# A change to a kernel

A Trainium2 kernel in raw Bass. Each change is traced through the code before it is run; then its result is given, and at the end why.

## The inputs

From the reference program:

~~~python
kernel_name = 'mk_flamingo_gated_d4_seqx_r4_6a131f'
~~~

The reference program's inputs, by name, type and shape:

~~~text
x: float32 [16, 256, 256]
ctx_1024: float32 [16, 256, 256]
mask_BxS2_bk1: bool [16, 256]
g_xattn: float32 [4]
g_ffn: float32 [4]
L0_xattn_Wq: float32 [256, 256]
L0_xattn_Wk: float32 [256, 256]
L0_xattn_Wv: float32 [256, 256]
L0_xattn_Wo: float32 [256, 256]
L0_xattn_lambda_q1: float32 [8]
L0_xattn_lambda_k1: float32 [8]
L0_xattn_lambda_q2: float32 [8]
L0_xattn_lambda_k2: float32 [8]
L0_xattn_subln_w: float32 [16]
L0_ffn_cn_w1: float32 [256, 256]
L0_ffn_cn_b1: float32 [256]
L0_ffn_cn_w2: float32 [256, 128]
L0_ffn_cn_b2: float32 [128]
L0_ffn_cn_w3: float32 [128, 64]
L0_ffn_cn_b3: float32 [64]
L0_ffn_cn_w4: float32 [64, 1]
L0_ffn_cn_b4: float32 [1]
L0_ffn_gc_w1: float32 [256, 128]
L0_ffn_gc_b1: float32 [128]
L0_ffn_gc_w2: float32 [128, 64]
L0_ffn_gc_b2: float32 [64]
L0_ffn_gc_w3: float32 [64, 1]
L0_ffn_gc_b3: float32 [1]
L0_ffn_adaptive_range: float32 [1]
L1_xattn_Wq: float32 [256, 512]
L1_xattn_Wkv: float32 [256, 1024]
L1_xattn_Wo: float32 [512, 256]
L1_xattn_ln_x_g: float32 [256]
L1_xattn_ln_x_b: float32 [256]
L1_xattn_ln_l_g: float32 [256]
L1_xattn_ln_l_b: float32 [256]
L1_xattn_ln_o_g: float32 [256]
L1_xattn_ln_o_b: float32 [256]
L1_ffn_router_w: float32 [256, 8]
L1_ffn_router_b: float32 [8]
L1_ffn_routed_w1: float32 [8, 256, 128]
L1_ffn_routed_w3: float32 [8, 256, 128]
L1_ffn_routed_w2: float32 [8, 128, 256]
L1_ffn_shared_w1: float32 [2, 256, 128]
L1_ffn_shared_w3: float32 [2, 256, 128]
L1_ffn_shared_w2: float32 [2, 128, 256]
L2_xattn_Wq: float32 [256, 256]
L2_xattn_bq: float32 [256]
L2_xattn_Wk: float32 [256, 256]
L2_xattn_bk: float32 [256]
L2_xattn_Wv: float32 [256, 256]
L2_xattn_bv: float32 [256]
L2_xattn_Wo: float32 [256, 256]
L2_xattn_bo: float32 [256]
L2_ffn_q_w: float32 [256, 256]
L2_ffn_q_b: float32 [256]
L2_ffn_k_w: float32 [256, 128]
L2_ffn_k_b: float32 [128]
L2_ffn_v_w: float32 [256, 128]
L2_ffn_v_b: float32 [128]
L2_ffn_o_w: float32 [256, 256]
L2_ffn_o_b: float32 [256]
L2_ffn_router_w: float32 [256, 8]
L2_ffn_router_b: float32 [8]
L2_ffn_w1: float32 [8, 256, 512]
L2_ffn_b1: float32 [8, 512]
L2_ffn_w2: float32 [8, 512, 256]
L2_ffn_b2: float32 [8, 256]
L3_xattn_Wq: float32 [256, 256]
L3_xattn_bq: float32 [256]
L3_xattn_Wk: float32 [256, 256]
L3_xattn_bk: float32 [256]
L3_xattn_Wv: float32 [256, 256]
L3_xattn_bv: float32 [256]
L3_ffn_w1: float32 [1024, 256]
L3_ffn_b1: float32 [1024]
L3_ffn_w2: float32 [256, 1024]
L3_ffn_b2: float32 [256]
~~~

## The kernel

This version passes the check below. Parts that the changes do not touch are left out, as marked.

~~~python
from contextlib import ExitStack
import numpy as np
import concourse.bass as bass
from concourse import mybir
P = 128
BATCH, T, D = 16, 256, 256
SLOTS = 2
PASSES = BATCH // SLOTS
TT = T // P
FC = D // P
EPS = 1e-5
LAMBDA_INIT = 0.8 - 0.6 * float(np.exp(-0.3 * 12))
L1_HEADS, L1_DIM = 8, 64
L1_KEYS = 2 * T
KT = L1_KEYS // P
MOE1, MOE1_ROUTED, MOE1_COLS = 10, 8, 2 * 128 + 2 * 128 + 256
MOE2, MOE2_COLS = 8, 2 * 512 + 4 * 256
STREAM_COLS = 2 * MOE2_COLS
RING1, RING2 = STREAM_COLS // MOE1_COLS, 2
EXPS = 2
RSQRT_MAGIC = float(0x5F3759DF)
MASKED = 3.0e38
ALU = mybir.AluOpType
ACT = mybir.ActivationFunctionType
AX_X = mybir.AxisListType.X
# ... lines 26 to 33 left out
RESIDENT = [
# ... lines 35 to 48 left out
RESIDENT_COLS = sum(n for _, n in RESIDENT)
STAGE = [("sel8q", 256), ("sel8k", 256), ("sel16q", 256), ("sel16k", 256), ("sel1", 1024), ("f3_w2", 2048)]
STAGE_COLS = sum(n for _, n in STAGE)
class HeadPlan:
    def __init__(self, name, heads, dim, v_of, group):
        self.name, self.heads, self.dim, self.v_of = name, heads, dim, v_of
        self.rows = group
        self.per_chunk = P // group if group else 0
        self.per_unit = 2 if group else 1
        self.units = heads // self.per_unit
        self.chunks = heads // self.per_chunk if group else 0
        self.shifts = self.chunks // 4 if group else 1
        self.units_per_item = 4 // self.per_unit if group else 1
        self.items = self.units // self.units_per_item
        self.backs = self.items // 4
    def place(self, h):
        return h // self.per_chunk, self.rows * (h % self.per_chunk)
    def item_starts(self, u):
        return u % self.units_per_item == 0
    def item_ends(self, u):
        return u % self.units_per_item == self.units_per_item - 1
# ... lines 70 to 72 left out
F2 = HeadPlan("f2", 16, 8, lambda h: h, 32)
PLANS = {a.name: a for a in (L0, L1, L2, F2)}
AUG8, AUG16 = 24, 56
SIGNALS = {
# ... lines 77 to 81 left out
    "s_mx": ("l0.max", "l1.max", "l2.max", "f2.max", "l3.max"), "s_qaug": ("l0.shift", "l2.shift", "f2.shift"),
    "s_mT": ("l1.shift", "l3.shift"), "s_P": ("l0.exp", "l1.exp", "l2.exp", "f2.exp"), "s_P3": ("l3.exp",),
    "s_pv": ("l0.pv", "l1.pv", "l2.pv", "f2.pv"), "s_back": ("l0.back", "l1.back", "l2.back", "f2.back"),
    "s_o": ("l0.norm",), "s_aT": ("l0.oT", "l1.oT", "l2.oT", "f2.oT"),
    "s_xadd": ("l0.out", "l1.out", "f1.down", "l2.out", "f2.down", "f2.b2", "l3.pv", "f3.out"),
    "s_gm": ("f0.mean",), "s_gw": ("f0.g3",), "s_g": ("f0.g1", "f0.g2", "f0.g3"), "s_hid": ("f0.h1", "f0.h2", "f0.h3"),
    "s_tht": ("f0.t",), "s_cur": ("f0.turn",), "s_cT": ("f0.cT",),
    "s_kvT": ("l1.cT", "l1.xT"), "s_qz": ("l1.q",), "s_k1": ("l1.kc", "l1.kl"), "s_v1": ("l1.vc", "l1.vl"),
    "s_lg": ("f1.lg", "f2.lg"), "s_top": ("f1.lg", "f2.lg"), "s_act": ("f1.gate", "f2.gate"), "s_silu": ("f1.up",),
    "s_up1": ("f1.up",), "s_gelu2": ("f2.up",), "s_up2": ("f2.up",), "s_w2hi": ("f2.w",), "s_w2": ("f2.w",), "s_xs": ("f2.xs",), "s_gt": ("f2.gate",), "s_cTr": ("f2.cTr",), "s_mla": ("f2.mla",),
    "s_qk3": ("l3.k", "l3.q"), "s_v3": ("l3.v",), "s_hq": ("f3.h",), "s_xfin": ("f3.out",),
}
READ = {
    "ctxT": "s_ctxT", **{n: "s_xnT" for n in SIGNALS["s_xnT"]}, **{n: "s_lo" for n in SIGNALS["s_lo"]},
    "l0.v": "s_v", "l2.v": "s_v", "f2.v": "s_v", **{n: "s_ksp" for n in SIGNALS["s_ksp"]}, **{n: "s_qsp" for n in SIGNALS["s_qsp"]},
    **{n: "s_mx" for n in SIGNALS["s_mx"]}, **{n: "s_qaug" for n in SIGNALS["s_qaug"]}, "l1.shift": "s_mT", "l3.shift": "s_mT",
    **{n: "s_P" for n in SIGNALS["s_P"]}, "l3.exp": "s_P3", **{n: "s_back" for n in SIGNALS["s_back"]},
    **{n: "s_aT" for n in SIGNALS["s_aT"]}, **{n: "s_xadd" for n in SIGNALS["s_xadd"]}, "f0.g1": "s_g", "f0.g2": "s_g", "f0.g3": "s_g",
    "f0.h1": "s_hid", "f0.h2": "s_hid", "f0.h3": "s_hid", "f0.t": "s_tht", "f0.cT": "s_cT", "l1.cT": "s_kvT", "l1.xT": "s_kvT",
# ... lines 101 to 104 left out
def steps_of(s, *names):
    return [(n.split(":")[0], s, int(n.split(":")[1]) if ":" in n else 0) for n in names]
def scores(plan, s):
    n = plan.name
    return [(n + ".max", s, u) for u in range(plan.units)] + [(n + ".shift", s, c) for c in range(plan.shifts)]
def values(plan, s):
    n, steps, backs = plan.name, [], 0
    for u in range(plan.units + 1):
        if u < plan.units:
            steps.append((n + ".exp", s, u))
        if u:
            steps.append((n + ".pv", s, u - 1))
        if u > 1 and (u - 1) // plan.units_per_item // 4 > backs:
            steps.append((n + ".back", s, backs))
            backs += 1
    return steps + [(n + ".back", s, k) for k in range(backs, plan.backs)]
def experts(n, s, count):
    return [(f"{n}.{what}", s, e) for e in range(count) for what in ("up", "down")]
def slot_steps(s):
    cycles = [(f"f0.{n}", s, c) for c in (1, 2) for n in ("cT", "h1", "h2", "h3", "t", "turn")]
    return (
        steps_of(s, "l0.ln", "l0.xT", "l0.q", "l0.qs:0", "l0.qs:1") + scores(L0, s) + values(L0, s)
        + steps_of(s, "l1.init", "l0.norm", "l0.oT", "l0.out", "f0.ln", "f0.xT", "f0.mean", "f0.h1:0", "f0.g1", "f0.h2:0", "f0.g2",
                   "f0.h3:0", "f0.g3", "f0.t:0", "f0.turn:0") + cycles
        + steps_of(s, "f0.add", "l1.ln", "l1.xT", "l1.q", "l1.kl", "l1.vl") + scores(L1, s) + values(L1, s)
        + steps_of(s, "l2.init", "l1.oT", "l1.out", "f1.ln", "f1.xT", "f1.lg", "f1.gate") + experts("f1", s, MOE1)
        + steps_of(s, "l2.ln", "l2.xT", "l2.bias", "l2.q", "l2.qs:0", "l2.qs:1") + scores(L2, s) + values(L2, s)
        + steps_of(s, "f2.init", "l2.oT", "l2.out", "f2.ln", "f2.xT", "f2.hs", "f2.k", "f2.v", "f2.ks:0", "f2.ks:1",
                   "f2.q", "f2.qs:0", "f2.qs:1") + scores(F2, s) + values(F2, s)
        + steps_of(s, "l3.init", "f2.oT", "f2.mla", "f2.xs", "f2.lg", "f2.gate", "f2.cTr", "f2.b2") + experts("f2", s, MOE2)
        + steps_of(s, "l3.ln", "l3.xT", "l3.q", "l3.max", "l3.shift", "l3.exp", "l3.pv", "f3.ln", "f3.xT", "f3.h:0", "f3.h:1",
                   "f3.out"))
def context_steps(s):
    lists = [
        steps_of(s, "l0.init", "ctxT", "l0.k", "l0.v", "l0.ks:0", "l0.ks:1"),
        steps_of(s, "l1.cln", "l1.cT", "l1.kc", "l1.vc"),
        steps_of(s, "l2.k", "l2.v", "l2.ks:0", "l2.ks:1"),
        steps_of(s, "l3.k", "l3.v"),
    ]
    if s == 0:
        lists.append([("f2.w", s, e) for e in range(MOE2)])
    return lists
ORDER = (
    "1017110167107000007007000006000700060660660006000600060600000660060660600600606060006000600666066066"
    "6666066066666066666606666066600026602600000200060660066020068008668666668600000606060600606600606060"
    "6060600000666066606600606006660600606066066066660660660606666606060600660609603660663606066006606063"
    "0066006063066906000609009060600006066066060060606060600006000060060660660666660606006006606066006006"
    "600600006666606066006060606006606006000600606605660666666066060666064666060605A666066506065060650606"
    "506005606056A0660660406660606006600066060060"
)
def in_order():
    lists = [iter(steps) for s in range(SLOTS) for steps in (slot_steps(s), *context_steps(s))]
    return [next(lists[int(n, 16)]) for n in ORDER]
SCHEDULE = in_order()
def numbered(steps):
    return {step: n + 1 for n, step in enumerate(steps)}
def steps_named(*names):
    return [step for step in SCHEDULE if step[0] in names]
COUNT = {sem: numbered(steps_named(*names)) for sem, names in SIGNALS.items()}
COUNT["s_mp"] = numbered([x for x in SCHEDULE if x[0].endswith(".shift") and x[2] == 0])
COUNT["s_oT"] = numbered([x for x in SCHEDULE if x[0].endswith(".pv") and x[0] != "l3.pv" and PLANS[x[0][:2]].item_ends(x[2])])
ITEM = numbered([x for x in SCHEDULE if x[0].endswith(".pv") and x[0] != "l3.pv" and PLANS[x[0][:2]].item_starts(x[2])])
UNIT_STEPS = steps_named(*READ)
UNIT = numbered(UNIT_STEPS)
BEFORE = {"l1": L0, "l2": L1, "f2": L2, "l3": F2}
def build(nc, x_in, ctx_in, mask_in, resident_in, stage_in, moe1_in, moe2_in, out):
    with ExitStack() as ctx:
        def sb(name, shape, dt=F32):
            return ctx.enter_context(nc.sbuf_tensor(name, shape, dt))
        def sem(name):
            return ctx.enter_context(nc.semaphore(name))
# ... lines 176 to 180 left out
        def mat(name, k):
            return W_[name].rearrange("p (k n) -> p k n", k=k)
# ... lines 183 to 192 left out
        def over(name, shape):
            return nc.alloc_sbuf_tensor_at(name, shape, F32R, offset=nc.sbuf_base - int(np.prod(shape[1:])) * 4)
        stream = sb("stream", [P, STREAM_COLS])
        stream_lo = over("stream_lo", [P, STREAM_COLS])
# ... lines 197 to 207 left out
        def per_slot(name, shape, dt=F32):
            return [sb(f"{name}{s}", shape, dt) for s in range(SLOTS)]
        def shared(name, shape, dt, name2, shape2):
            first, second = [], []
            for s in range(SLOTS):
                first.append(sb(f"{name}{s}", shape, dt))
                n = int(np.prod(shape[1:])) * 4
                second.append(nc.alloc_sbuf_tensor_at(f"{name2}{s}", shape2, F32, offset=nc.sbuf_base - n))
            return first, second
# ... lines 217 to 224 left out
        qsp, qz = shared("qsp", [P, 8, T], F32R, "qz", [P, L1_HEADS, T])
        ksp, k1 = shared("ksp", [P, 8, T], F32R, "k1", [P, 4, L1_KEYS])
        va = per_slot("va", [P, KT * L1_HEADS * (L1_DIM + 1)])
# ... lines 228 to 234 left out
        mT = per_slot("mT", [P, T], BF16)
        gate = per_slot("gate", [P, TT, 8])
        rms = per_slot("rms", [P, 32])
        gsm = per_slot("gsm", [P, 64])
        b2q, b2h = W_["f3_b2"], tmp[:, 0:D // 2].bitcast(F16)
        l1g, l1b, l2bo = W_["lno_g"], W_["lno_b"], W_["l2_bo"]
        wbank = [ctx.enter_context(nc.psum_tensor(f"w{i}", [P, 1024], F32)) for i in range(3)]
        obank = [ctx.enter_context(nc.psum_tensor(f"o{i}", [P, 512], F32)) for i in range(2)]
        s_res = sem("s_res")
        s_stage = sem("s_stage")
        s_setup = sem("s_setup")
        s_setup_act = sem("s_setup_act")
        s_pass_end = sem("s_pass_end")
        s_go = sem("s_go")
        s_out = sem("s_out")
        S = {n: sem(n) for n in (*COUNT, "s_wfull", "s_dve", "s_pool", "s_x0", "s_x1", "s_cx0", "s_cx1",
                                 *(f"s_moe1_{n}" for n in range(RING1)), *(f"s_moe2_{n}" for n in range(RING2)))}
        s_x, s_cx = [S["s_x0"], S["s_x1"]], [S["s_cx0"], S["s_cx1"]]
        def after(name, step, s, u=0):
            return S[name], COUNT[name][step, s, u]
        def full(eng, step, s, u=0):
            eng.wait_ge(S["s_wfull"], UNIT[step, s, u])
            return wbank[(UNIT[step, s, u] - 1) % 3]
        def by_heads(plan, s):
            return va[s][:, 0:1024].rearrange("p (k h d) -> p k h d", k=TT, h=16)
        def by_heads1(s):
            return va[s][:, :].rearrange("p (k h d) -> p k h d", k=KT, h=L1_HEADS)
        def tokens(buf, chunks=FC):
            return buf[:, 0:TT * chunks * P].rearrange("p (t c) -> p t c", t=TT)
        def spread_views(plan, buf, w, j):
            c = plan.shifts
            to = buf[:, 0:4 * c, :].rearrange("p (c j b) t -> p c j b t", c=c, j=2)[:, :, j]
            frm = w[:, :].rearrange("p (b c t) -> p c b t", b=2, c=2)[:, 0:c]
            return to, frm
        def expert1(e):
            w = stream[:, e % RING1 * MOE1_COLS:(e % RING1 + 1) * MOE1_COLS]
            return (w[:, 0:256].rearrange("p (k n) -> p k n", k=FC), w[:, 256:512].rearrange("p (k n) -> p k n", k=FC),
                    w[:, 512:768].rearrange("p (k n) -> p k n", k=1))
        def expert2(e):
            cols = slice(e % RING2 * MOE2_COLS, (e % RING2 + 1) * MOE2_COLS)
            return ksp[e % RING2][:, :, :].rearrange("p a t -> p (a t)"), stream_lo[:, cols], stream[:, cols]
        def first_and_second(w):
            return w[:, 0:1024].rearrange("p (k n) -> p k n", k=FC), w[:, 1024:2048].rearrange("p (k n) -> p k n", k=4)
        block = ctx.enter_context(nc.Block())
        def pass_end(eng, i):
            eng.drain().then_inc(s_pass_end, 1)
            eng.wait_ge(s_go, i + 1)
        @block.tensor
        def _(pe):
            ident = W_["ident"]
            def take(step, s, u=0):
                n = UNIT[step, s, u] - 1
                if n >= 3:
                    last = UNIT_STEPS[n - 3]
                    pe.wait_ge(*after(READ[last[0]], *last))
                return wbank[n % 3]
            def filled(mm):
                mm.then_inc(S["s_wfull"], 1)
            def transpose_tokens(w, n_chunks, cols_of):
                for c in range(n_chunks):
                    for tt in range(TT):
                        mm = pe.transpose(w[:, c * T + tt * P:c * T + tt * P + P], cols_of(tt, c), ident)
                return mm
            def transpose_features(w, src, n_chunks=FC):
                return transpose_tokens(w, n_chunks, lambda tt, c: src[:, tt, c * P:(c + 1) * P])
            def by_features(w, weight, act, m0, ms, col0=0):
                for j in range(ms):
                    for k in range(FC):
                        mm = pe.matmul(w[:, col0 + j * T:col0 + j * T + T],
                                       weight[:, k, (m0 + j) * P:(m0 + j + 1) * P], act[:, k, :],
                                       start=(k == 0), stop=(k == FC - 1))
                return mm
            def by_tokens(w, act, weight, n, kc, tiles=TT, stride=None):
                for tt in range(tiles):
                    o = tt * (stride or n)
                    for k in range(kc):
                        mm = pe.matmul(w[:, o:o + n], act[:, k, tt * P:(tt + 1) * P], weight[:, k, :],
                                       start=(k == 0), stop=(k == kc - 1))
                return mm
# ... lines 314 to 412 left out
            def values_by_exps(plan, s, u):
# ... lines 414 to 418 left out
                if u == 0:
                    if plan is L1:
                        pe.wait_ge(*after("s_v1", "l1.vc", s))
                    pe.wait_ge(*(after("s_v1", "l1.vl", s) if plan is L1 else after("s_v", st + ".v", s)))
                pe.wait_ge(*after("s_P", st + ".exp", s, u))
                o = obank[i % 2]
                if plan is L1:
# ... lines 426 to 437 left out
            def back(plan, s, k):
                w = take(plan.name + ".back", s, k)
                pe.wait_ge(*after("s_oT", plan.name + ".pv", s, (4 * k + 4) * plan.units_per_item - 1))
                m = L1_DIM + 1 if plan is L1 else P
                for i in range(4):
                    for tt in range(TT):
                        mm = pe.transpose(w[:, i * T + tt * P:i * T + tt * P + m],
                                          oth[s][0:m, i, tt * P:(tt + 1) * P], ident[0:m, 0:m])
                filled(mm)
# ... lines 447 to 491 left out
            def ffn_1(what, s, e):
                w1, w3, w2 = expert1(e)
                w = take("f1." + what, s, e)
                if what == "lg":
                    pe.wait_ge(*after("s_xnT", "f1.xT", s))
                    filled(by_tokens(w, xnT[s], mat("r1_w", FC), 8, FC))
                elif what == "up":
# ... lines 499 to 501 left out
                else:
                    pe.wait_ge(*after("s_up1", "f1.up", s, e))
                    filled(by_tokens(w, oth[s][:, 1:2, :], w2, D, 1))
            def ffn_2(what, s, e):
# ... lines 506 to 511 left out
                elif what == "lg":
                    pe.wait_ge(*after("s_mla", "f2.mla", s))
                    mm = by_tokens(w, xnT[s], mat("r2_w", FC), 8, FC)
                elif what == "cTr":
                    pe.wait_ge(*after("s_gt", "f2.gate", s))
                    for tt in range(TT):
                        mm = pe.transpose(w[0:8, tt * P:(tt + 1) * P], gate[s][:, tt, :], ident)
                elif what == "b2":
                    pe.wait_ge(*after("s_cTr", "f2.cTr", s))
                    for tt in range(TT):
                        mm = pe.matmul(w[:, tt * D:(tt + 1) * D], kvT[s][0:8, 1, tt * P:(tt + 1) * P], W_["f2_b2"][0:8, :],
                                       start=True, stop=True)
                elif what == "up":
                    pe.wait_ge(*after("s_w2", "f2.w", 0, e))
                    pe.wait_ge(*after("s_xs", "f2.xs", s))
                    hi, lo = (first_and_second(p)[0] for p in expert2(e)[0:2])
                    xhi, xlo = qsp[s][:, 4:6, :], qsp[s][:, 6:8, :]
                    for j in range(4):
                        parts = [(wt, a, k) for wt, a in ((hi, xhi), (lo, xhi), (hi, xlo)) for k in range(FC)]
                        for n, (wt, a, k) in enumerate(parts):
                            mm = pe.matmul(w[:, j * T:(j + 1) * T], wt[:, k, j * P:(j + 1) * P], a[:, k, :],
                                           start=(n == 0), stop=(n == len(parts) - 1))
                else:
                    pe.wait_ge(*after("s_up2", "f2.up", s, e))
                    hi, lo = (first_and_second(p)[1] for p in expert2(e)[0:2])
                    for tt in range(TT):
                        parts = [(a, wt, k) for a, wt in ((ob_hi[s], hi), (oth_lo[s], hi), (ob_hi[s], lo)) for k in range(4)]
                        for n, (a, wt, k) in enumerate(parts):
                            mm = pe.matmul(w[:, tt * D:(tt + 1) * D], a[:, k, tt * P:(tt + 1) * P], wt[:, k, :],
                                           start=(n == 0), stop=(n == len(parts) - 1))
                filled(mm)
            def layer_3(what, s):
# ... lines 544 to 565 left out
                else:
                    pe.wait_ge(*after("s_P3", "l3.exp", s))
                    pe.wait_ge(*after("s_v3", "l3.v", s))
                    v3 = va[s][:, 0:TT * (D + 1)].rearrange("p (k n) -> p k n", k=TT)
                    mm = by_tokens(w, oth[s][:, 0:2, :], v3, D + 1, TT, stride=512)
                filled(mm)
            def ffn_3(what, s, c):
                w = take("f3." + what, s, c)
                if what == "h":
                    pe.wait_ge(*after("s_xnT", "f3.xT", s))
                    filled(by_features(w, mat("f3_w1", FC), xnT[s], 4 * c, 4))
                else:
                    pe.wait_ge(*after("s_hq", "f3.h", s, 1))
                    hq = ob[s][:, 0:512].bitcast(FP8).rearrange("p (m t) -> p m t", m=8)
                    filled(by_tokens(w, hq, w2q, D, 8))
# ... lines 581 to 617 left out
        def _(act):
            act.wait_ge(s_res, 16)
            for j, (name, a) in enumerate((("g_x", 0), ("g_f", 4))):
                act.activation(tg[:, a:a + 4], W_[name], ACT.Tanh).then_inc(s_setup_act, 1)
            act.wait_ge(s_setup, 2)
            act.activation(nlam[:, 2:4], nlam[:, 0:2], ACT.Exp).then_inc(s_setup_act, 1)
            act.wait_ge(s_setup, 3)
            def evac(out_ap, in_ap, sig):
                act.activation(out_ap, in_ap, ACT.Copy).then_inc(S[sig], 1)
            def chunks_of(w, n=FC):
                return w[:, 0:n * T].rearrange("p (c t) -> p c t", c=n)
            def biased(dst, w, bias, n, func=ACT.Identity, **more):
                for c in range(n):
                    h = act.activation(dst[:, c, :], w[:, c * T:(c + 1) * T], func, bias=bias[:, c:c + 1], **more)
                return h
# ... lines 633 to 658 left out
            def exps(plan, s, u):
                w = full(act, plan.name + ".exp", s, u)
                n = COUNT["s_P"][plan.name + ".exp", s, u] - 1
                if n >= EXPS:
                    act.wait_ge(S["s_pv"], n - EXPS + 1)
                scale = {"l0": 8 ** -0.5, "l1": 1.0 / L1_DIM, "l2": 0.25, "f2": 8 ** -0.5}[plan.name]
                act.activation(pt[:, n % EXPS, :], w[:, :], ACT.Exp, scale=scale).then_inc(S["s_P"], 1)
            def keep_item(plan, s, u):
                i = u // plan.units_per_item
                if i >= 4:
                    full(act, plan.name + ".back", s, i // 4 - 1)
                act.wait_ge(*after("s_pv", plan.name + ".pv", s, u))
                m = L1_DIM + 1 if plan is L1 else P
                bank = obank[(COUNT["s_oT"][plan.name + ".pv", s, u] - 1) % 2]
                evac(oth[s][0:m, i % 4, :], bank[0:m, 0:T], "s_oT")
            with act.Fori(0, PASSES) as it:
                for step, s, u in SCHEDULE:
# ... lines 676 to 697 left out
                    elif step == "f0.g3":
                        act.wait_ge(*after("s_g", "f0.g2", s))
                        act.activation(qz[s][0:64, 4, 0:P], onesf[0:64, :], ACT.Copy, scale=gsm[s][0:64, 3:4]).then_inc(S["s_gw"], 1)
                        w = full(act, step, s)
                        act.activation(gsm[s][:, 4:5], w[:, 0:1], ACT.Tanh, scale=0.5, bias=halfb[:, 1:2]).then_inc(S["s_g"], 1)
# ... lines 703 to 737 left out
                    elif step == "f1.gate":
                        act.wait_ge(*after("s_top", "f1.lg", s))
                        act.activation(gsm[s][:, 4:6], gsm[s][:, 2:4], ACT.Tanh, scale=0.5).then_inc(S["s_act"], 1)
                    elif step == "f1.up":
                        w = full(act, step, s, u)
                        act.activation(oth[s][:, 0, :], w[:, 0:T], ACT.Silu).then_inc(S["s_silu"], 1)
                    elif step == "f2.mla":
                        biased(xnT[s], full(act, step, s), W_["f2_ob"], FC).then_inc(S["s_mla"], 1)
                    elif step == "f2.gate":
                        act.wait_ge(*after("s_top", "f2.lg", s))
# ... lines 748 to 751 left out
                    elif step == "f2.up":
                        biased(oth[s], full(act, step, s, u), W_["f2_b1"][:, 4 * u:4 * u + 4], 4, ACT.Gelu).then_inc(S["s_gelu2"], 1)
                    elif step in ("l3.q", "l3.k"):
                        o = 0 if what == "q" else 2
# ... lines 756 to 765 left out
        def _(dve):
            chain = [0]
            def link(ins):
                chain[0] += 1
                ins.then_inc(S["s_dve"], 1)
                dve.wait_ge(S["s_dve"], chain[0])
            def signal(ins, name, step, s, u=0):
                ins.then_inc(S[name], 1)
                dve.wait_ge(*after(name, step, s, u))
            def stats_of(src, to):
                for tt in range(TT):
                    h = dve.bn_stats(stats[:, tt, :], src(tt))
                link(h)
                for tt in range(TT):
                    h = dve.bn_aggr(to[:, tt, :], stats[:, tt, :])
                return h
            def rsqrt(v, y):
                t = nt[:, 0:v.shape[-1]]
                link(dve.tensor_scalar(y.bitcast(I32), v.bitcast(I32), -0.5, RSQRT_MAGIC, ALU.mult, ALU.add))
                for _ in range(3):
                    link(dve.scalar_tensor_tensor(t, y, -0.5, y, ALU.mult, ALU.mult))
                    link(dve.tensor_tensor(t, t, v, ALU.mult))
                    link(dve.scalar_tensor_tensor(y, t, 1.5, y, ALU.add, ALU.mult))
# ... lines 789 to 804 left out
            def add_to_x(step, s, u, gate_ap, stride=D):
                w = full(dve, step, s, u)
                for tt in range(TT):
                    h = dve.scalar_tensor_tensor(x[s][:, tt, :], w[:, tt * stride:tt * stride + D], gate_ap(tt), x[s][:, tt, :],
                                                 ALU.mult, ALU.add)
                signal(h, "s_xadd", step, s, u)
            def spread_attention(plan, what, s, u):
# ... lines 812 to 837 left out
                elif what == "shift":
                    if u == 0:
                        dve.wait_ge(*after("s_mx", st + ".max", s, plan.units - 1))
                        m, hb = mx[s][:, :, 0:plan.heads], hib[:, :, 0:plan.heads]
                        aug = AUG8 if plan.rows == 32 else AUG16
# ... lines 843 to 846 left out
                        link(dve.tensor_scalar(g[:, :, :, aug], hb, -1.0, None, ALU.mult))
                        dve.tensor_tensor(g[:, :, :, aug + 1], hb, m, ALU.subtract).then_inc(S["s_mp"], 1)
                    w = full(dve, st + ".shift", s, u)
                    q = qsp[s][:, 4 * u:4 * u + 4, :]
                    dve.tensor_tensor(q, q.bitcast(F32), w[:, :].rearrange("p (c t) -> p c t", t=T), ALU.add).then_inc(S["s_qaug"], 1)
            def turn_maxima(step, s, heads, at):
                m, hb = mx[s][:, :, 0:heads], hib[:, :, 0:heads]
                link(dve.tensor_copy(hb, m))
                link(dve.tensor_scalar(mp1[:, :, at:at + heads], hb, -1.0, None, ALU.mult))
                dve.tensor_tensor(mp1[:, :, at + heads:at + 2 * heads], hb, m, ALU.subtract).then_inc(S["s_mp"], 1)
                w = full(dve, step, s)
                dve.tensor_copy(mT[s][:, :], w[:, 0:T]).then_inc(S["s_mT"], 1)
# ... lines 859 to 910 left out
            def out1(s):
                w = full(dve, "l1.out", s)
                y = tmp[:, :].rearrange("p (t c) -> p t c", t=TT)
                h = normalise(y, w[:, 0:TT * D].rearrange("p (t c) -> p t c", t=TT))
                signal(h, "s_xadd", "l1.out", s)
                link(dve.tensor_tensor(y, y, l1g.unsqueeze(1).to_broadcast([P, TT, D]), ALU.mult))
                link(dve.tensor_tensor(y, y, l1b.unsqueeze(1).to_broadcast([P, TT, D]), ALU.add))
                link(dve.tensor_tensor(x[s][:, :, :], x[s][:, :, :], y, ALU.add))
# ... lines 919 to 932 left out
            def gate1(s):
                g = gsm[s]
                at = g[:, 60:64]
                dve.wait_ge(*after("s_act", "f1.gate", s))
                dve.tensor_scalar(g[:, 6:8], g[:, 4:6], 0.5, 0.5, ALU.mult, ALU.add)
                link(dve.tensor_scalar(g[:, 8:10], g[:, 4:6], -0.5, 0.5, ALU.mult, ALU.add))
# ... lines 939 to 946 left out
            def gate2(s):
                g = gsm[s]
                at, ex = g[:, 60:64], g[:, 16:32].rearrange("p (t n) -> p t n", t=TT)
                second = g[:, 32:48].rearrange("p (t n) -> p t n", t=TT)
                dve.wait_ge(*after("s_act", "f2.gate", s))
                for tt in range(TT):
                    dve.tensor_scalar(gate[s][:, tt, :], W_["iota8"], at[:, 2 * tt:2 * tt + 1], None, ALU.is_equal)
# ... lines 954 to 973 left out
            def once(ins):
                count[0] += 1
                ins.then_inc(setup_chain, 1)
                dve.wait_ge(setup_chain, count[0])
# ... lines 978 to 997 left out
            dve.tensor_scalar(l2bo, W_["l2_bo"], tg[:, 2:3], None, ALU.mult).then_inc(s_setup, 1)
            dve.wait_ge(s_setup, 2)
            dve.wait_ge(s_setup_act, 3)
            once(dve.tensor_tensor(nlam[:, 0:1], nlam[:, 3:4], nlam[:, 2:3], ALU.subtract))
            dve.tensor_scalar(nlam[:, 0:1], nlam[:, 0:1], LAMBDA_INIT, None, ALU.subtract).then_inc(s_setup, 1)
            dve.wait_ge(s_setup, 3)
            with dve.Fori(0, PASSES) as it:
                for step, s, u in SCHEDULE:
                    stage, what = step.split(".") if "." in step else (step, "")
                    if what == "ln":
                        if stage == "l0":
                            dve.wait_ge(s_x[s], 32)
                            dve.tensor_scalar(maskb[s][:, :], mrow[s][:, :], 1.0, MASKED, ALU.subtract, ALU.mult)
                        signal(normalise(xt[s], x[s], stage == "l1"), "s_xt", step, s)
                    elif step in ("l2.v", "f2.v") or stage in ("l0", "l2", "f2") and what in ("k", "q", "max", "shift"):
# ... lines 1013 to 1042 left out
                    elif step == "l1.shift":
                        dve.wait_ge(*after("s_mx", "l1.max", s, L1.units - 1))
                        turn_maxima(step, s, L1_HEADS, 0)
                    elif step == "l1.out":
                        out1(s)
                    elif step == "f1.lg":
                        g = gsm[s]
                        top = top_two(step, s, g[:, 16:32].rearrange("p (t n) -> p t n", t=TT), "r1_b")
                        dve.tensor_tensor(g[:, 2:4], top[:, :, 0], top[:, :, 1], ALU.subtract).then_inc(S["s_top"], 1)
                    elif step == "f1.gate":
                        gate1(s)
                    elif step == "f1.up":
                        w = full(dve, step, s, u)
                        dve.wait_ge(*after("s_silu", step, s, u))
                        dve.tensor_tensor(oth[s][:, 1, :], w[:, 512:512 + T], oth[s][:, 0, :], ALU.mult).then_inc(S["s_up1"], 1)
                    elif step == "f1.down":
                        r = u - (MOE1 - MOE1_ROUTED)
# ... lines 1060 to 1065 left out
                    elif step == "f2.lg":
                        lg = gsm[s][:, 0:16].rearrange("p (t n) -> p t n", t=TT)
                        top = top_two(step, s, lg, "r2_b")
                        dve.tensor_tensor(lg, lg, top[:, :, 0:1].to_broadcast([P, TT, 8]), ALU.subtract).then_inc(S["s_top"], 1)
                    elif step == "f2.gate":
                        gate2(s)
                    elif step == "f2.b2":
                        w = full(dve, step, s)
                        signal(dve.tensor_tensor(x[s][:, :, :], x[s][:, :, :], w[:, 0:512].rearrange("p (t c) -> p t c", t=TT), ALU.add),
                               "s_xadd", step, s)
                    elif step == "f2.xs":
                        dve.wait_ge(*after("s_mla", "f2.mla", s))
                        link(dve.tensor_copy(qsp[s][:, 4:6, :], xnT[s][:, :, :]))
                        dve.tensor_tensor(qsp[s][:, 6:8, :], xnT[s][:, :, :], qsp[s][:, 4:6, :].bitcast(F32), ALU.subtract)\
                           .then_inc(S["s_xs"], 1)
                    elif step == "f2.w":
                        hi, _, w = expert2(u)
                        dve.wait_ge(S[f"s_moe2_{u % RING2}"], 16 * (u // RING2 + 1))
                        if u < RING2:
                            full(dve, "f2.exp", u, F2.units - 1)
                        else:
                            full(dve, "f2.down", 0, u - RING2)
                            full(dve, "f2.down", 1, u - RING2)
                        dve.tensor_copy(hi, w).then_inc(S["s_w2hi"], 1)
                    elif step == "f2.up":
                        dve.wait_ge(*after("s_gelu2", step, s, u))
                        link(dve.tensor_copy(ob_hi[s][:, :, :], oth[s][:, :, :]))
                        dve.tensor_tensor(oth_lo[s][:, :, :], oth[s][:, :, :], ob_hi[s][:, :, :].bitcast(F32), ALU.subtract).then_inc(S["s_up2"], 1)
                    elif step == "f2.down":
                        add_to_x(step, s, u, lambda tt: gate[s][:, tt, u:u + 1])
                    elif step == "l3.v":
                        w = full(dve, step, s)
# ... lines 1098 to 1121 left out
        def _(pool):
            chain = [0]
            def link(ins):
                chain[0] += 1
                ins.then_inc(S["s_pool"], 1)
                pool.wait_ge(S["s_pool"], chain[0])
            def zeros_and_ones(st, s):
                if st in BEFORE:
                    pool.wait_ge(*after("s_pv", BEFORE[st].name + ".pv", s, BEFORE[st].units - 1))
                if st == "l1":
                    ones = by_heads1(s)[:, :, :, L1_DIM:]
                elif st == "l3":
                    ones = va[s][:, 0:TT * (D + 1)].rearrange("p (k n) -> p k n", k=TT)[:, :, D:]
                else:
                    dd = 8 if st == "f2" else 16
                    v = by_heads(PLANS[st], s)
                    link(pool.memset(v[:, :, :, dd:32], 0.0))
                    ones = v[:, :, :, dd:dd + 1]
                pool.memset(ones, 1.0).then_inc(S["s_vinit"], 1)
            pool.wait_ge(s_setup, 3)
            with pool.Fori(0, PASSES) as it:
                for step, s, u in SCHEDULE:
                    stage, what = step.split(".") if "." in step else (step, "")
                    if what == "init":
                        zeros_and_ones(stage, s)
                    elif step == "l0.norm":
                        o = ob[s][:, 0:512].rearrange("p (n d) -> p n d", d=16)
                        pool.wait_ge(*after("s_ms", step, s))
                        link(pool.tensor_tensor(o, o, rms[s][:, :].unsqueeze(2).to_broadcast([P, 32, 16]), ALU.mult))
                        pool.tensor_tensor(o, o, subw[:, :].unsqueeze(1).to_broadcast([P, 32, 16]), ALU.mult).then_inc(S["s_o"], 1)
                    elif step == "f2.w":
                        hi, lo, w = expert2(u)
                        pool.wait_ge(*after("s_w2hi", step, s, u))
                        pool.tensor_tensor(lo, w, hi.bitcast(F32), ALU.subtract).then_inc(S["s_w2"], 1)
                    elif step == "l2.bias":
                        pool.wait_ge(*after("s_xt", "l2.ln", s))
                        pool.tensor_tensor(x[s][:, :, :], x[s][:, :, :], l2bo.unsqueeze(1).to_broadcast([P, TT, D]), ALU.add)\
                            .then_inc(S["s_xb"], 1)
                pass_end(pool, it)
        @block.sync
        def _(sp):
            sp.dma_start(res[:, :], resident_in).then_inc(s_res, 16)
            sp.dma_start(stream[:, :], stage_in).then_inc(s_stage, 16)
            sp.wait_ge(s_res, 16)
            sp.wait_ge(s_setup, 1)
            sp.sem_inc(s_out, 16 * SLOTS)
            with sp.Fori(0, PASSES) as it:
                def element(ap, s):
                    return ap[bass.ds(it * SLOTS + s, 1)]
                def used(step, e):
                    full(sp, step, 0, e)
                    full(sp, step, 1, e)
                for s in range(SLOTS):
                    sp.dma_start(cx[s][:, :, :], element(ctx_in, s).rearrange("o (t p) c -> p (o t) c", p=P)).then_inc(s_cx[s], 16)
                sp.wait_ge(s_out, 16 * SLOTS)
                sp.sem_clear(s_out)
                for s in range(SLOTS):
                    sp.dma_start(x[s][:, :, :], element(x_in, s).rearrange("o (t p) c -> p (o t) c", p=P)).then_inc(s_x[s], 16)
                    sp.dma_start(mrow[s][:, :], element(mask_in, s)).then_inc(s_x[s], 16)
                for e in range(MOE1):
                    n = e % RING1
                    if e >= RING1:
                        used("f1.down", e - RING1)
                    sp.dma_start(stream[:, n * MOE1_COLS:(n + 1) * MOE1_COLS], moe1_in[e]).then_inc(S[f"s_moe1_{n}"], 16)
                for e in range(MOE2):
                    n = e % RING2
                    if e >= RING2:
                        used("f2.down", e - RING2)
                    else:
                        used("f1.down", max(f for f in range(MOE1) if f % RING1 * MOE1_COLS < (n + 1) * MOE2_COLS
                                            and (f % RING1 + 1) * MOE1_COLS > n * MOE2_COLS))
                    sp.dma_start(stream[:, n * MOE2_COLS:(n + 1) * MOE2_COLS], moe2_in[e]).then_inc(S[f"s_moe2_{n}"], 16)
                for s in range(SLOTS):
                    sp.wait_ge(*after("s_xfin", "f3.out", s))
                    sp.dma_start(element(out, s).rearrange("o (t p) c -> p (o t) c", p=P), x[s][:, :, :]).then_inc(s_out, 16)
                sp.wait_ge(s_pass_end, 4)
                for q in (*S.values(), s_pass_end):
                    sp.sem_clear(q)
                sp.sem_inc(s_go, 1)
            sp.wait_ge(s_out, 16 * SLOTS)
def _columns(w):
    k = w.shape[0] // P
    return np.ascontiguousarray(w.reshape(k, P, -1).transpose(1, 0, 2)).reshape(P, -1)
def _column(b):
    return np.ascontiguousarray(b.reshape(-1, P).T)
def _rows(v):
    return np.broadcast_to(v.reshape(1, -1), (P, v.size))
def _padded(w):
    out = np.zeros((P, w.shape[1]), np.float32)
    out[:w.shape[0]] = w
    return out
def _select(rows, dim, parts):
    m = np.zeros((32, P), np.float32)
    for g in range(P // rows):
        for part in parts:
            for d in range(dim):
                m[dim * g + d, rows * g + part * dim + d] = 1.0
    return np.tile(m, (4, 1))
# ... lines 1220 to 1259 left out
def _stage(a):
    sel1 = np.zeros((P, L1_HEADS, P), np.float32)
    for h in range(L1_HEADS):
        sel1[[h, L1_HEADS + h], h] = 1.0
    parts = []
    for rows, dim in ((32, 8), (64, 16)):
        parts += [_select(rows, dim, (0, 1)), _select(rows, dim, (2,)), _select(rows, dim, (0, 2)), _select(rows, dim, (1,))]
    return np.concatenate(parts + [sel1.reshape(P, -1), _columns(a["L3_ffn_w2"].T)], axis=1)
def _moe1(a):
    out = []
    for kind, n in (("shared", MOE1 - MOE1_ROUTED), ("routed", MOE1_ROUTED)):
        for e in range(n):
            out.append(np.concatenate([_columns(a[f"L1_ffn_{kind}_w1"][e]), _columns(a[f"L1_ffn_{kind}_w3"][e]),
                                       a[f"L1_ffn_{kind}_w2"][e]], axis=1))
    return np.stack(out)
def _moe2(a):
    return np.stack([np.concatenate([_columns(a["L2_ffn_w1"][e]), _columns(a["L2_ffn_w2"][e])], axis=1) for e in range(MOE2)])
def kernel(**inputs):
# ... lines 1278 to 1287 left out
    for name, v in arrays.items():
        v = np.ascontiguousarray(v)
        feed[f"in_{name}_dram"] = v
        args.append(nc.dram_tensor(f"in_{name}_dram", v.shape, _mybir.dt.from_np(v.dtype), kind="ExternalInput").ap())
    args.append(nc.dram_tensor("out_0_dram", (BATCH, T, D), F32, kind="ExternalOutput").ap())
# ... lines 1293 to 1296 left out
~~~

## The check

Each version is built for the chip and then run in the instruction-level simulator with its race detector on. The run must end, and the outputs must be finite and agree with the reference within bounds. A version can fail by a data race, a semaphore race, a deadlock, NaN or inf, wrong values, a read of memory that it has not written, or a refusal by the build. The simulator fills memory that was never written with NaN and refuses most reads of bytes that still belong to an earlier tile.

## Change 1, to the kernel above

~~~diff
--- before.py
+++ after.py
@@ -88,7 +88,7 @@
     "s_tht": ("f0.t",), "s_cur": ("f0.turn",), "s_cT": ("f0.cT",),
     "s_kvT": ("l1.cT", "l1.xT"), "s_qz": ("l1.q",), "s_k1": ("l1.kc", "l1.kl"), "s_v1": ("l1.vc", "l1.vl"),
     "s_lg": ("f1.lg", "f2.lg"), "s_top": ("f1.lg", "f2.lg"), "s_act": ("f1.gate", "f2.gate"), "s_silu": ("f1.up",),
-    "s_up1": ("f1.up",), "s_gelu2": ("f2.up",), "s_up2": ("f2.up",), "s_w2hi": ("f2.w",), "s_w2": ("f2.w",), "s_xs": ("f2.xs",), "s_gt": ("f2.gate",), "s_cTr": ("f2.cTr",), "s_mla": ("f2.mla",),
+    "s_up1": ("f1.up",), "s_gelu2": ("f2.up",), "s_up2": ("f2.up",), "s_xs": ("f2.xs",), "s_gt": ("f2.gate",), "s_cTr": ("f2.cTr",), "s_mla": ("f2.mla",),
     "s_qk3": ("l3.k", "l3.q"), "s_v3": ("l3.v",), "s_hq": ("f3.h",), "s_xfin": ("f3.out",),
 }
 READ = {
@@ -141,16 +141,14 @@
         steps_of(s, "l2.k", "l2.v", "l2.ks:0", "l2.ks:1"),
         steps_of(s, "l3.k", "l3.v"),
     ]
-    if s == 0:
-        lists.append([("f2.w", s, e) for e in range(MOE2)])
     return lists
 ORDER = (
-    "1017110167107000007007000006000700060660660006000600060600000660060660600600606060006000600666066066"
-    "6666066066666066666606666066600026602600000200060660066020068008668666668600000606060600606600606060"
-    "6060600000666066606600606006660600606066066066660660660606666606060600660609603660663606066006606063"
-    "0066006063066906000609009060600006066066060060606060600006000060060660660666660606006006606066006006"
-    "600600006666606066006060606006606006000600606605660666666066060666064666060605A666066506065060650606"
-    "506005606056A0660660406660606006600066060060"
+    "1016110156106000006006000005000600050550550005000500050500000550050550500500505050005000500555055055"
+    "5555055055555055555505555055500025502500000200050550055020057007557555557500000505050500505500505050"
+    "5050500000555055505500505005550500505055055055550550550505555505050500550508503550553505055005505053"
+    "0055005053055805000508008050500005055055050050505050500005000050050550550555550505005005505055005005"
+    "5005000055555050550050505050055050050005005055055055555505505055505455505050955505505050505050505005"
+    "050590550550405550505005500055050050"
 )
 def in_order():
     lists = [iter(steps) for s in range(SLOTS) for steps in (slot_steps(s), *context_steps(s))]
@@ -240,7 +238,12 @@
         l1g, l1b, l2bo = W_["lno_g"], W_["lno_b"], W_["l2_bo"]
         wbank = [ctx.enter_context(nc.psum_tensor(f"w{i}", [P, 1024], F32)) for i in range(3)]
         obank = [ctx.enter_context(nc.psum_tensor(f"o{i}", [P, 512], F32)) for i in range(2)]
+        split = nc.dram_tensor("split", (MOE2, 2, P, MOE2_COLS), F32, kind="Internal").ap()
         s_res = sem("s_res")
+        s_raw = [sem("s_raw0"), sem("s_raw1")]
+        s_split_hi = sem("s_split_hi")
+        s_split_lo = sem("s_split_lo")
+        s_kept = [sem("s_kept0"), sem("s_kept1")]
         s_stage = sem("s_stage")
         s_setup = sem("s_setup")
         s_setup_act = sem("s_setup_act")
@@ -272,7 +275,10 @@
                     w[:, 512:768].rearrange("p (k n) -> p k n", k=1))
         def expert2(e):
             cols = slice(e % RING2 * MOE2_COLS, (e % RING2 + 1) * MOE2_COLS)
-            return ksp[e % RING2][:, :, :].rearrange("p a t -> p (a t)"), stream_lo[:, cols], stream[:, cols]
+            return ksp[e % RING2][:, :, :].rearrange("p a t -> p (a t)"), stream_lo[:, cols]
+        def split_buffers(e):
+            i = e % 2
+            return (va[i][:, 0:MOE2_COLS], ksp[i][:, :, :].rearrange("p a t -> p (a t)"), qsp[i][:, :, :].rearrange("p a t -> p (a t)"))
         def first_and_second(w):
             return w[:, 0:1024].rearrange("p (k n) -> p k n", k=FC), w[:, 1024:2048].rearrange("p (k n) -> p k n", k=4)
         block = ctx.enter_context(nc.Block())
@@ -522,9 +528,9 @@
                         mm = pe.matmul(w[:, tt * D:(tt + 1) * D], kvT[s][0:8, 1, tt * P:(tt + 1) * P], W_["f2_b2"][0:8, :],
                                        start=True, stop=True)
                 elif what == "up":
-                    pe.wait_ge(*after("s_w2", "f2.w", 0, e))
+                    pe.wait_ge(S[f"s_moe2_{e % RING2}"], 32 * (e // RING2 + 1))
                     pe.wait_ge(*after("s_xs", "f2.xs", s))
-                    hi, lo = (first_and_second(p)[0] for p in expert2(e)[0:2])
+                    hi, lo = (first_and_second(p)[0] for p in expert2(e))
                     xhi, xlo = qsp[s][:, 4:6, :], qsp[s][:, 6:8, :]
                     for j in range(4):
                         parts = [(wt, a, k) for wt, a in ((hi, xhi), (lo, xhi), (hi, xlo)) for k in range(FC)]
@@ -533,7 +539,7 @@
                                            start=(n == 0), stop=(n == len(parts) - 1))
                 else:
                     pe.wait_ge(*after("s_up2", "f2.up", s, e))
-                    hi, lo = (first_and_second(p)[1] for p in expert2(e)[0:2])
+                    hi, lo = (first_and_second(p)[1] for p in expert2(e))
                     for tt in range(TT):
                         parts = [(a, wt, k) for a, wt in ((ob_hi[s], hi), (oth_lo[s], hi), (ob_hi[s], lo)) for k in range(4)]
                         for n, (a, wt, k) in enumerate(parts):
@@ -621,6 +627,12 @@
                 act.activation(tg[:, a:a + 4], W_[name], ACT.Tanh).then_inc(s_setup_act, 1)
             act.wait_ge(s_setup, 2)
             act.activation(nlam[:, 2:4], nlam[:, 0:2], ACT.Exp).then_inc(s_setup_act, 1)
+            for e in range(MOE2):
+                raw, hi, _ = split_buffers(e)
+                act.wait_ge(s_raw[e % 2], 16 * (e // 2 + 1))
+                if e >= 2:
+                    act.wait_ge(s_kept[e % 2], 32 * (e // 2))
+                act.activation(hi, raw, ACT.Copy).then_inc(s_split_hi, 1)
             act.wait_ge(s_setup, 3)
             def evac(out_ap, in_ap, sig):
                 act.activation(out_ap, in_ap, ACT.Copy).then_inc(S[sig], 1)
@@ -1001,6 +1013,12 @@
             once(dve.tensor_tensor(nlam[:, 0:1], nlam[:, 3:4], nlam[:, 2:3], ALU.subtract))
             dve.tensor_scalar(nlam[:, 0:1], nlam[:, 0:1], LAMBDA_INIT, None, ALU.subtract).then_inc(s_setup, 1)
             dve.wait_ge(s_setup, 3)
+            for e in range(MOE2):
+                raw, hi, lo = split_buffers(e)
+                dve.wait_ge(s_split_hi, e + 1)
+                if e >= 2:
+                    dve.wait_ge(s_kept[e % 2], 32 * (e // 2))
+                dve.tensor_tensor(lo, raw, hi.bitcast(F32), ALU.subtract).then_inc(s_split_lo, 1)
             with dve.Fori(0, PASSES) as it:
                 for step, s, u in SCHEDULE:
                     stage, what = step.split(".") if "." in step else (step, "")
@@ -1078,15 +1096,6 @@
                         link(dve.tensor_copy(qsp[s][:, 4:6, :], xnT[s][:, :, :]))
                         dve.tensor_tensor(qsp[s][:, 6:8, :], xnT[s][:, :, :], qsp[s][:, 4:6, :].bitcast(F32), ALU.subtract)\
                            .then_inc(S["s_xs"], 1)
-                    elif step == "f2.w":
-                        hi, _, w = expert2(u)
-                        dve.wait_ge(S[f"s_moe2_{u % RING2}"], 16 * (u // RING2 + 1))
-                        if u < RING2:
-                            full(dve, "f2.exp", u, F2.units - 1)
-                        else:
-                            full(dve, "f2.down", 0, u - RING2)
-                            full(dve, "f2.down", 1, u - RING2)
-                        dve.tensor_copy(hi, w).then_inc(S["s_w2hi"], 1)
                     elif step == "f2.up":
                         dve.wait_ge(*after("s_gelu2", step, s, u))
                         link(dve.tensor_copy(ob_hi[s][:, :, :], oth[s][:, :, :]))
@@ -1149,10 +1158,6 @@
                         pool.wait_ge(*after("s_ms", step, s))
                         link(pool.tensor_tensor(o, o, rms[s][:, :].unsqueeze(2).to_broadcast([P, 32, 16]), ALU.mult))
                         pool.tensor_tensor(o, o, subw[:, :].unsqueeze(1).to_broadcast([P, 32, 16]), ALU.mult).then_inc(S["s_o"], 1)
-                    elif step == "f2.w":
-                        hi, lo, w = expert2(u)
-                        pool.wait_ge(*after("s_w2hi", step, s, u))
-                        pool.tensor_tensor(lo, w, hi.bitcast(F32), ALU.subtract).then_inc(S["s_w2"], 1)
                     elif step == "l2.bias":
                         pool.wait_ge(*after("s_xt", "l2.ln", s))
                         pool.tensor_tensor(x[s][:, :, :], x[s][:, :, :], l2bo.unsqueeze(1).to_broadcast([P, TT, D]), ALU.add)\
@@ -1162,6 +1167,20 @@
         def _(sp):
             sp.dma_start(res[:, :], resident_in).then_inc(s_res, 16)
             sp.dma_start(stream[:, :], stage_in).then_inc(s_stage, 16)
+            for e in range(MOE2):
+                if e >= 2:
+                    hi, lo = split_buffers(e)[1:]
+                    sp.wait_ge(s_split_lo, e - 1)
+                    sp.dma_start(split[e - 2, 0], hi.bitcast(F32)).then_inc(s_kept[e % 2], 16)
+                    sp.dma_start(split[e - 2, 1], lo.bitcast(F32)).then_inc(s_kept[e % 2], 16)
+                sp.dma_start(split_buffers(e)[0], moe2_in[e]).then_inc(s_raw[e % 2], 16)
+            for e in (MOE2 - 2, MOE2 - 1):
+                hi, lo = split_buffers(e)[1:]
+                sp.wait_ge(s_split_lo, e + 1)
+                sp.dma_start(split[e, 0], hi.bitcast(F32)).then_inc(s_kept[e % 2], 16)
+                sp.dma_start(split[e, 1], lo.bitcast(F32)).then_inc(s_kept[e % 2], 16)
+            for n in range(2):
+                sp.wait_ge(s_kept[n], 32 * (MOE2 // 2))
             sp.wait_ge(s_res, 16)
             sp.wait_ge(s_setup, 1)
             sp.sem_inc(s_out, 16 * SLOTS)
@@ -1190,7 +1209,11 @@
                     else:
                         used("f1.down", max(f for f in range(MOE1) if f % RING1 * MOE1_COLS < (n + 1) * MOE2_COLS
                                             and (f % RING1 + 1) * MOE1_COLS > n * MOE2_COLS))
-                    sp.dma_start(stream[:, n * MOE2_COLS:(n + 1) * MOE2_COLS], moe2_in[e]).then_inc(S[f"s_moe2_{n}"], 16)
+                    hi, lo = expert2(e)
+                    sp.dma_start(lo.bitcast(F32), split[e, 1]).then_inc(S[f"s_moe2_{n}"], 16)
+                    if e < RING2:
+                        full(sp, "f2.exp", e, F2.units - 1)
+                    sp.dma_start(hi.bitcast(F32), split[e, 0]).then_inc(S[f"s_moe2_{n}"], 16)
                 for s in range(SLOTS):
                     sp.wait_ge(*after("s_xfin", "f3.out", s))
                     sp.dma_start(element(out, s).rearrange("o (t p) c -> p (o t) c", p=P), x[s][:, :, :]).then_inc(s_out, 16)
~~~

### Trace

1. Hunks in order.
 - `SIGNALS`: `s_w2hi` and `s_w2` go.
 - Lists and `ORDER`: the `f2.w` list goes and the digits are renumbered.
 - Declarations: DRAM `split` (8, 2, 128, 2048), and semaphores `s_raw[2]`, `s_split_hi`, `s_split_lo`, `s_kept[2]`.
 - `expert2`: returns only `ksp[e % 2]` and half of `stream_lo`. `split_buffers(e)`: `va[e % 2]` raw, `ksp[e % 2]` hi, `qsp[e % 2]` lo.
 - PE `ffn_2`: `up` waits for `s_moe2_n` at 32 per use.
 - ACT: prologue of eight hi copies. DVE: prologue of eight subtractions; loop branch `f2.w` removed. Pool: branch `f2.w` removed.
 - SP: prologue of raw loads and split stores; per-pass loads now take lo into `stream_lo` and hi into `ksp`.

2. The order string. With `f2.w` gone, slot 0 owns lists 0 to 4 and slot 1 owns 5 to 9. The old list 5 was `f2.w`, so 6 becomes 5, 7 becomes 6 and A becomes 9. The start `1017110167107` becomes `1016110156106`, as it must. Old digits 5: one in `605660`, one in `605A`, three in `A666066506065060650606`, three in `506005606056A`. That is eight, equal to `MOE2`. The sequence is otherwise kept.

3. Shapes. `va` has 4*8*65 = 2080 columns, so `0:MOE2_COLS` (2048) fits. `ksp` and `qsp` are 8*256 = 2048 columns each. The `moe2_in[e]` rows are 2048 wide. All operands match, and SBUF does not grow.

4. Raw load handshake. Does a load of expert 2 overwrite raw 0 too early? SP at e=2 waits `s_split_lo` for 1, which DVE gives after its subtraction of expert 0. That subtraction waited `s_split_hi` for 1, so ACT has also read. `s_raw[0]` then goes 16 to 32, and ACT at e=2 waits 16*(1+1)=32. At e=7, `s_raw[1]` must reach 64: loads 1, 3, 5, 7 give 64. No two raw loads on one semaphore are in flight together.

5. Store handshake. For e=2, ACT and DVE wait `s_kept[0]` for 32; SP at e=2 stores hi 0 and lo 0, 16 each. At e=6 they wait 96, after stores 0, 2, 4. The next stores on that semaphore need `s_split_lo` of the newer expert, which follows both waits. The tail stores 6 and 7 and waits 32*4 = 128 on each. Four experts times 32 is 128. Hi of e cannot overwrite `ksp` under the DVE read of e-2, because raw e was issued after that subtraction. This part closes.

6. Can the prologue deadlock? SP stops on `s_split_lo` before its `s_setup` wait. It has already issued `resident_in` and `stage_in`. DVE's `s_setup` 3 needs `s_setup_act` 3 from ACT, which needs `s_setup` 2 from DVE; ACT gives its third increment before its new loop. Printed lines show no setup dependence on SP beyond the two loads. Part of DVE's setup (978 to 997) is left out, as is Pool-independent setup elsewhere. No cycle appears.

7. Who else touches `va`, `ksp` and `qsp` during the prologue? The first DVE loop work comes after its own eight subtractions. ACT's likewise comes after its eight copies. DVE `l0.ln` waits `s_x[s]` at 32, loaded only after SP's final `s_kept` waits. PE writes only PSUM, and its projections need data derived from `cx` or `x`.

8. Pool is the remaining engine. Its printed start is `pool.wait_ge(s_setup, 3)`, followed at once by `pool.Fori(0, PASSES)`. The first digit of `ORDER` is 1, the first context list of slot 0, whose first element is `l0.init`. Pool then calls `zeros_and_ones("l0", 0)`. Is there a wait there? `if st in BEFORE` has keys `l1`, `l2`, `f2`, `l3`; `l0` is absent, so none. Pool issues `link(pool.memset(v[:, :, :, dd:32], 0.0))` with dd=16, where `v = by_heads(...)` is `va[0][:, 0:1024]`. Then it sets `ones` at 16:17 to 1.0. Slot 1's `l0.init` (digit 6) does the same to `va[1]`.

9. What stands against that write? SP issues `sp.dma_start(split_buffers(0)[0], moe2_in[0])` into `va[0][:, 0:2048]` near its beginning, with no wait. Nothing orders it with Pool: Pool waits on `s_setup` alone, and the raw DMA signals only `s_raw[0]`, which ACT waits on. ACT reads `va[0]`, DVE reads it after `s_split_hi`, and experts 2, 4 and 6 are loaded there later. DVE enters its prologue only after `s_setup` 3, the very value that releases Pool. So DVE's first read of `va[0]` and Pool's memset are released together, and the later raw loads overlap or follow the memset with no ordering. Could another semaphore order them? Pool's earlier waits are only that `s_setup` and its own `s_pool` chain. The two accesses hit the same bytes of `va`, unordered on every schedule. That is a data race.

10. Consequence in values. If the memset lands while raw 0 is in use, expert weights are spoilt in half of the 32-column groups. If raw 2, 4, 6 land after it, the zeros and ones for l0's augmented V are lost, because `l0.init` is not repeated in pass 0. Wrong numbers would follow, but the detector sees the race first.

11. Loop loads. `s_moe2_n` gets 32 per expert; `up` waits 32*(e//2+1), up to 128 at e=6. The next pair on that semaphore is issued only after both `f2.down` fills, which follow PE's wait for the full 32. `stream_lo` overlays `stream`; the lo load follows `used("f1.down", ...)`. Hi into `ksp[e]` for e<2 follows `f2.exp` unit fills of slot e, PE's last score read. For e>=2 `used` covers both halves. These close.

12. `split` in DRAM: SP waits both `s_kept` semaphores at 128 before its loop, so reads follow landed writes. The Trainium skill's DMA page asks for exactly the full completion count before a dependent DMA, and that is met.

13. A side question: hi and lo reach F32R buffers through a DMA with a `bitcast(F32)` destination. The values were rounded by ACT and DVE into F32R tiles before storage, and no cast occurs. Whether the builder objects is not visible in these lines; the Trainium skill does not say.

14. Weighing. The split handshake, the counts and the loop loads hold. The fault is Pool's `l0.init` memset of `va[0]` and `va[1]`, released by `s_setup` 3, while the prologue still loads and reads raw weights there. It needs no particular timing to be unordered. The forecast is a data race in the first pass's opening, ahead of any value comparison.

Verdict before the run: it fails with a data race (chance of passing: 4 in 100).

### Result

The version failed with a data race.

~~~text
RaceCondition: Single-core race (core 0)
WRITE(va0) without proper synchronization with prior op READ(va0) which is Activation instruction #4, but this WRITE is only synchronized with Activation instructions through #3.
Prior Instruction I-3685 : ACT Activation wait:S[s_raw0]>=16 out=[dt.float32r@ksp0_set:[[2048, 128], [1, 2048]]] in=[dt.float32@va0_set:[[2080, 128], [1, 2048]], 0, 1, 0] func=ActivationFunctionType.Copy  update:S[s_split_hi]++1
Current Instruction I-6330 :  PL Memset out=[dt.float32@va0_set+16:[[2080, 128], [32, 32], [1, 16]]] mode=Const constant=0  update:S[s_pool]++1
~~~

## Trying a fix

Steps 8 and 9: I-6330 is Pool's `l0.init` memset of `va0`, and I-3685 is ACT's first hi copy, instruction #4. Pool needs one wait after all raw uses of both `va` buffers; `s_split_lo` at `MOE2` follows every raw load, copy and subtraction.

~~~diff
--- before.py
+++ after.py
@@ -1149,4 +1149,5 @@
                 pool.memset(ones, 1.0).then_inc(S["s_vinit"], 1)
             pool.wait_ge(s_setup, 3)
+            pool.wait_ge(s_split_lo, MOE2)
             with pool.Fori(0, PASSES) as it:
                 for step, s, u in SCHEDULE:
~~~

DVE's eighth subtraction follows ACT's eighth copy and, through it, the raw loads, so Pool starts after every use of `va`. The stores still in flight read only `ksp` and `qsp`, which `l0.init` leaves alone. No part of the prologue waits on Pool, so no cycle appears. What remains is a second fault behind the first, in left-out setup lines or in the loop loads of `ksp`; the printed waits there seem complete. Chance of passing: 84 in 100.

The patched version passed the check.

The run confirms that Pool's early start was the only fault the check met; the patched version was not run on a chip. The patch cures the fault and keeps the whole split prologue. It gives up any overlap of Pool's `l0.init` with that prologue's raw loads, copies and subtractions; the last stores may still be in flight beside it. A finer place is `zeros_and_ones` for `l0`, where slot 0 needs `s_split_lo` at 7 and slot 1 at 8; that form was not run.

## Why change 1 failed

In the passing kernel Pool's `l0.init` needed no wait in the first pass, because no prologue used `va`; `s_setup` was enough.

The rule that decides comes from the message and the code: a write must be ordered behind every earlier reader of its bytes. The Trainium skill's architecture page says engines synchronize only through semaphores, so a chip is exposed too: spoilt weights, or V padding overwritten by a later raw load (not run).

The trace in hindsight. Steps 8 and 9 decided it. Step 10's "half of the 32-column groups" holds for the 64 groups of the 2048 weight columns: the memset hits the 32 groups of the first 1024 columns, 16 columns in each. Step 9 is false in "are released together": DVE's first read of `va[0]` also needs `s_split_hi` 1, hence raw load 0 and ACT's copy. Step 9 named the raw DMA and DVE reads beside ACT's, while the message pairs Pool with ACT's read; the missing order is the same. The patched version settles step 13's doubt about the `bitcast(F32)` destinations in the build and simulator, and step 6's about a deadlock, which rested partly on left-out setup lines.

To carry over. When a one-time prologue borrows buffers that the main loop owns, check each engine's first access to them in the loop, above all an initialising write with no wait, such as Pool's `l0.init` memset. A setup semaphore whose increments follow none of the prologue's work puts no later access behind that work.
